# A change to a kernel

A Trainium2 kernel in raw Bass. Each change is traced through the code before it is run; then its result is given, and at the end why.

## The inputs

From the reference program:

~~~python
kernel_name = 'mk_dlrm_tower_d1_rec_r8_75e179'
~~~

The reference program's inputs, by name, type and shape:

~~~text
dense_ctx: float32 [2048, 16]
ids: int32 [2048, 40]
tbl_0: float32 [12500, 32]
tbl_1: float32 [125000, 32]
tbl_2: float32 [1000, 32]
tbl_3: float32 [1000, 32]
tbl_4: float32 [1250, 32]
tbl_5: float32 [1250, 32]
tbl_6: float32 [125000, 32]
tbl_7: float32 [1250, 32]
tbl_8: float32 [1250, 32]
tbl_9: float32 [1250, 32]
tbl_10: float32 [1250, 32]
tbl_11: float32 [12500, 32]
tbl_12: float32 [1000, 32]
tbl_13: float32 [1250, 32]
tbl_14: float32 [125000, 32]
tbl_15: float32 [1250, 32]
tbl_16: float32 [1250, 32]
tbl_17: float32 [1000, 32]
tbl_18: float32 [1250, 32]
tbl_19: float32 [1000, 32]
tbl_20: float32 [12500, 32]
tbl_21: float32 [12500, 32]
tbl_22: float32 [125000, 32]
tbl_23: float32 [12500, 32]
tbl_24: float32 [1000, 32]
tbl_25: float32 [1250, 32]
tbl_26: float32 [1250, 32]
tbl_27: float32 [125000, 32]
tbl_28: float32 [125000, 32]
tbl_29: float32 [12500, 32]
tbl_30: float32 [125000, 32]
tbl_31: float32 [1250, 32]
tbl_32: float32 [1000, 32]
tbl_33: float32 [1000, 32]
tbl_34: float32 [1000, 32]
tbl_35: float32 [1000, 32]
tbl_36: float32 [1000, 32]
tbl_37: float32 [1000, 32]
tbl_38: float32 [1000, 32]
tbl_39: float32 [1000, 32]
W_top1: float32 [32, 512]
b_top1: float32 [512]
W_top2: float32 [512, 256]
b_top2: float32 [256]
W_top3: float32 [256, 1]
L0_rec_W: float32 [780, 32, 32]
L0_rec_dense_w: float32 [780, 16]
L0_rec_dense_b: float32 [16]
L0_rec_gamma: float32 [16]
L0_rec_beta: float32 [16]
~~~

## The kernel

This version passes the check below. Parts that the changes do not touch are left out, as marked.

~~~python
import concourse.bass as bass
import concourse.mybir as mybir
from concourse.alu_op_type import AluOpType as ALU
from contextlib import ExitStack
F32 = mybir.dt.float32
I32 = mybir.dt.int32
BF16 = mybir.dt.bfloat16
FP16 = mybir.dt.float16
ACT = mybir.ActivationFunctionType
AX = mybir.AxisListType
FIELDS, EMB, DENSE, BATCH = 40, 32, 16, 2048
LN_EPS = 1e-3
SLOTS = 4
GROUPS = FIELDS // SLOTS
CB = 512
BT = CB // 128
CHUNKS = BATCH // CB
HID1, HID2 = 512, 256
M1, M2 = HID1 // 128, HID2 // 128
ROW = SLOTS * EMB
PICK_P = 128
PICKED = ((2, 3, 12, 17), (19, 24, 32, 33), (34, 35, 36, 37))
PG = len(PICKED)
GATHERED = (38, 39, 4, 5, 7, 8, 9, 10, 13, 15, 16, 18, 25, 26, 31, 0, 11, 20, 21, 23, 29, 1, 6, 14, 22, 27, 28, 30)
FIELD_AT = [f for g in PICKED for f in g] + list(GATHERED)
PICK_V = [[10 if f in (4, 5) else 8 for f in g] for g in PICKED]
V_AT = [[sum(v[:r]) for r in range(SLOTS)] for v in PICK_V]
V_SUM = [sum(v) for v in PICK_V]
STAGE_AT = [sum(V_SUM[:g]) * EMB for g in range(PG + 1)]
PARTS = 3
PAIRS = []
for _s in range(GROUPS):
# ... lines 33 to 35 left out
NP = len(PAIRS)
NH = 2 * NP
FIRST = [min(n for n, p in enumerate(PAIRS) if s in p[1:]) for s in range(GROUPS)]
DIAG = (((0, 1), (0, 2), (1, 3)), ((3, 0), (2, 1), (2, 3)))
W_START = [SLOTS * EMB * sum(1 if p[0] == "full" else 2 for p in PAIRS[:n]) for n in range(NP + 1)]
W_COLS = W_START[-1]
W_CUTS = [0] + [W_START[FIRST[s]] for s in (2, 4, 6, 8)] + [W_COLS]
T_RING = 3
U_RING = 6
X_RING = 12
X_COLS = 16
HOT_LEAD = 2
HOT_RING = 4
STAGE_SLOT = 3
assert STAGE_AT[-1] <= (X_RING - STAGE_SLOT) * BT * ROW
TURNS = CB // 32
COLS_AT = {FIRST[s] - 3: s for s in range(PG, GROUPS)}
PICK_AT = {11: (0, 0), 12: (0, 1), 13: (0, 2), 14: (0, 3), 26: (1, 0), 27: (1, 1), 29: (1, 2), 30: (1, 3),
           44: (2, 0), 45: (2, 1), 47: (2, 2), 48: (2, 3)}
PIECES = list(PICK_AT.values())
OWN_PICKS = {0: [(2, 0), (2, 1)], 1: [(2, 2), (2, 3)]}
OWN_HOTS = {(0, 0): [(2, 0)], (0, 1): [(2, 1)], (1, 0): [(2, 2)], (1, 1): [(2, 3)]}
DW_EARLY = 4 * 8
def piece_blocks(g, k):
    return [v for v in (2 * k, 2 * k + 1) if v < max(PICK_V[g])]
MLP_KINDS = [("rows", 0), ("turn", 0)] + [("layer1", m) for m in range(M1)] + [("layer2", m) for m in range(M2)] \
    + [("layer3", 0)]
MLP_STEPS = len(MLP_KINDS)
MLP_PLACES = ((2,), (15,), (16,), (17,), (18,), (19,), (20, 21, 22, 23), (36, 37, 38, 39), (41, 42))
MLP_NEEDS = {"turn": 0, "layer1": 1, "layer2": 1 + M1, "layer3": MLP_STEPS - 2}
LN_OPS, ROOT_OP = 10, 5
LN_AT = {3 + n + (1 if n > ROOT_OP else 0): n for n in range(LN_OPS)}
ROOT_AT = 3 + ROOT_OP + 1
def block_no(c, g, v):
    at = [(gg, vv) for gg, k in PIECES for vv in piece_blocks(gg, k)]
    return c * len(at) + at.index((g, v))
BLOCKS = sum(len(piece_blocks(*piece)) for piece in PIECES)
def by_vector(c, v):
    return c == 0 or v % 2 == 0
def hots_made(c, g, v, vector):
    n = block_no(c, g, v) + 1
    first = min(n, BLOCKS)
    rest = [by_vector(1, vv) for gg, k in PIECES for vv in piece_blocks(gg, k)]
    later = sum(rest[i % BLOCKS] == vector for i in range(max(n - BLOCKS, 0)))
    return (first if vector else 0) + later
def side_uses():
    out = [("pick", 0, 0), ("pick", 0, 1)]
    for c in range(CHUNKS):
        for p in range(NP):
            if c == 0 and p in OWN_PICKS:
                out += [("pick", 0, g) for g, k in OWN_PICKS[p] if k == 0]
            if c > 0:
                out += [("mlp", c - 1, n) for n, places in enumerate(MLP_PLACES) if places[0] == p]
            if c + 1 < CHUNKS and p in PICK_AT and PICK_AT[p][1] == 0:
                out.append(("pick", c + 1, PICK_AT[p][0]))
    return out
SIDE = side_uses()
def tower(nc, ids, pick_ids, wide_scratch, pick_tables, iota, base_rows, dense_ctx, table, w_pairs, dense_w, dense_b, gamma, beta, eye, group_sum,
          w1, b1, w2, b2, w3, out):
    ctx = ExitStack()
    with ctx:
        def sb(name, shape, dt=F32):
            return ctx.enter_context(nc.sbuf_tensor(name, shape, dt))
        def sem(name):
            return ctx.enter_context(nc.semaphore(name))
        index = sb("index", [128, GROUPS - PG, CHUNKS, TURNS], I32)
        base = sb("base", [128, GROUPS - PG])
        x_rows = sb("x_rows", [128, X_RING, TURNS, EMB])
        x_cols = sb("x_cols", [128, X_COLS, CB])
        w_sb = sb("w_sb", [128, W_COLS])
        parts = [sb(f"parts{g}", [PICK_P, PARTS, V_SUM[g] * EMB], BF16) for g in range(PG)]
        wide = sb("wide", [PICK_P, 2, SLOTS, CB], FP16)
        hot = sb("hot", [PICK_P, HOT_RING, SLOTS, CB], BF16)
        iota_sb = sb("iota_sb", [PICK_P, 2, 18])
        dw = sb("dw", [128, NH * 2, DENSE])
        u = sb("u", [128, U_RING, 2, CB])
        ident = sb("ident", [128, 128])
# ... lines 113 to 137 left out
        hid2 = sb("hid2", [128, M2, CB])
        y_row = sb("y_row", [1, CB])
        stage = x_rows[0:PICK_P, STAGE_SLOT:, :, :].rearrange("p a b n -> p (a b n)")
        tables_sb = [stage[:, STAGE_AT[g]:STAGE_AT[g + 1]] for g in range(PG)]
        t_ps = ctx.enter_context(nc.psum_tensor("t_ps", [128, T_RING, 2, CB], F32))
        side_ps = ctx.enter_context(nc.psum_tensor("side_ps", [128, CB], F32))
        h_ps = ctx.enter_context(nc.psum_tensor("h_ps", [128, CB], F32))
        def last_ps(n):
            return t_ps[:, n // 2 % T_RING, n % 2, :]
        index_in = [sem(f"index_in{i}") for i in range(2)]
        gathered = [[sem(f"gathered{i}_{s}") for s in range(PG, GROUPS)] for i in range(2)]
        ids_cast, iota_in = sem("ids_cast"), sem("iota_in")
        table_in = [sem(f"table_in{g}") for g in range(PG)]
        wide_in = [sem(f"wide_in{i}") for i in range(2)]
        part_high, part_rest, part_mid, part_low = sem("part_high"), sem("part_rest"), sem("part_mid"), sem("part_low")
        hot_dve, hot_square, hot_act, hot_used = sem("hot_dve"), sem("hot_square"), sem("hot_act"), sem("hot_used")
# ... lines 154 to 166 left out
        def half_no(c, p, half):
            return c * NH + 2 * p + half + 1
        def pair_no(c, p):
            return c * NP + p + 1
        def group_no(c, s):
            return c * PG + s + 1 if s < PG else c * (GROUPS - PG) + s - PG + 1
        def group_ok(s):
            return pick_ok if s < PG else cols_ok
        def mlp_no(c, n):
            return c * MLP_STEPS + n + 1
        def half_of(g, half):
            cut = V_AT[g][2] * EMB
            return slice(half * cut, cut if half == 0 else V_SUM[g] * EMB)
        def x_of(c, s):
            return (c * GROUPS + s) % X_COLS
        def ring_of(c, s):
            return (group_no(c, s) - 1) % X_RING
        @block.gpsimd
        def _(pool):
            pool.dma_start(wide_scratch, pick_ids).then_inc(ids_cast, 16)
            for c in range(CHUNKS):
                for s in range(PG, GROUPS):
                    if (c, s) == (0, PG):
                        pool.wait_ge(index_ok, 1)
                    if (c, s) == (0, PG + 1):
                        pool.wait_ge(index_ok, GROUPS - PG)
                    if (c, s) == (0, PG + STAGE_SLOT):
                        pool.wait_ge(part_low, 2 * PG)
                    if group_no(c, s) > X_RING:
                        pool.wait_ge(cols_ok, group_no(c, s) - X_RING)
                    for n in range(TURNS):
                        pool.indirect_dma_start(
                            x_rows[:, ring_of(c, s), n, :], None, table,
                            bass.IndirectOffsetOnAxis(ap=index[:, s - PG, c, n:n + 1], axis=0),
                        ).then_inc(gathered[c % 2][s - PG], 16)
        @block.sync
        def _(sp):
            def load_wide(c, g):
                n = c * PG + g
                if n >= 2:
                    cc, gg = divmod(n - 2, PG)
                    last = max(PICK_V[gg]) - 1
                    sp.wait_ge(hot_dve, hots_made(cc, gg, last, True))
                    if cc > 0:
                        sp.wait_ge(hot_act, hots_made(cc, gg, last, False))
                sp.dma_start(wide[:, n % 2, :, :].rearrange("p r n -> p (r n)"),
                             wide_scratch[n:n + 1, :].to_broadcast([PICK_P, SLOTS * CB])).then_inc(wide_in[n % 2], 16)
            sp.dma_start(index[:, 0, :, :], ids[:, 0, :, :]).then_inc(index_in[0], 16)
            sp.dma_start(base[:, :], base_rows).then_inc(index_in[0], 16)
            sp.dma_start(index[:, 1:, :, :], ids[:, 1:, :, :]).then_inc(index_in[1], 16)
            def load_table(g):
                sp.dma_start(tables_sb[g], pick_tables[:, STAGE_AT[g]:STAGE_AT[g + 1]]).then_inc(table_in[g], 16)
            def load_w(i):
                sp.dma_start(w_sb[:, W_CUTS[i]:W_CUTS[i + 1]], w_pairs[:, W_CUTS[i]:W_CUTS[i + 1]]).then_inc(w_in[i], 16)
            def load_dw(tiles, landed):
                for k in range(SLOTS):
                    src = dense_w[k:k + 1, tiles]
                    sp.dma_start(dw[k * EMB:(k + 1) * EMB, tiles, :],
                                 src.to_broadcast([EMB, src.shape[1], DENSE])).then_inc(landed, 16)
            load_table(0)
            sp.dma_start(iota_sb[:, :, :], iota).then_inc(iota_in, 16)
            sp.wait_ge(ids_cast, 16)
            load_wide(0, 0)
            load_table(1)
            load_wide(0, 1)
            load_w(0)
            load_dw(slice(0, DW_EARLY), dw_in)
            load_table(2)
            load_wide(0, 2)
            load_w(1)
            sp.dma_start(ident[:, :], eye).then_inc(ident_in, 16)
            load_w(2)
            load_dw(slice(DW_EARLY, None), dw_late_in)
            for i in range(3, len(W_CUTS) - 1):
                load_w(i)
            for dst, src in small:
                sp.dma_start(dst, src).then_inc(small_in, 16)
            for c in range(1, CHUNKS):
                for g in range(PG):
                    load_wide(c, g)
        @block.scalar
        def _(act):
            def cols_out(c, s):
                act.wait_ge(hot_used, block_no(c, s, max(PICK_V[s]) - 1) + 1)
                if c * GROUPS + s >= X_COLS:
                    act.wait_ge(u_ok, half_no((c * GROUPS + s - X_COLS) // GROUPS, NP - 1, 1))
                nc.scalar.activation(x_cols[:, x_of(c, s), :], side_ps[:, :], ACT.Copy).then_inc(pick_ok, 1)
            def split_high(g, half):
                act.wait_ge(table_in[g], 16)
                nc.scalar.activation(parts[g][:, 0, half_of(g, half)], tables_sb[g][:, half_of(g, half)], ACT.Copy)\
                  .then_inc(part_high, 1)
            def split_mid(g, half):
                act.wait_ge(part_rest, 2 * g + half + 1)
                nc.scalar.activation(parts[g][:, 1, half_of(g, half)], tables_sb[g][:, half_of(g, half)], ACT.Copy)\
                  .then_inc(part_mid, 1)
            def hots(c, g, v):
                n = block_no(c, g, v)
                if v <= 1:
                    act.wait_ge(wide_in[(c * PG + g) % 2], 16 * ((c * PG + g) // 2 + 1))
                if n >= HOT_RING:
                    act.wait_ge(hot_used, n - HOT_RING + 1)
                for half in (0, 1):
                    if v >= PICK_V[g][2 * half]:
                        continue
                    column = v + (8 if PICK_V[g][2 * half] == 10 else 0)
                    op = nc.scalar.activation(hot[:, n % HOT_RING, 2 * half:2 * half + 2, :],
                                              wide[:, (c * PG + g) % 2, 2 * half:2 * half + 2, :], ACT.Square,
                                              bias=iota_sb[:, 1, column:column + 1])
                op.then_inc(hot_square, 1)
                act.wait_ge(hot_square, hots_made(c, g, v, False))
                used = slice(0 if v < PICK_V[g][0] else 2, SLOTS)
                nc.scalar.activation(hot[:, n % HOT_RING, used, :], hot[:, n % HOT_RING, used, :], ACT.Relu,
                                     bias=1.0, scale=-1.0).then_inc(hot_act, 1)
            def sums_out(c):
                act.wait_ge(summed, pair_no(c, NP - 1))
                if c >= 1:
                    act.wait_ge(mlp_mm, mlp_no(c - 1, 0))
                nc.scalar.activation(h_sums[:, :], h_ps[:, :], ACT.Copy).then_inc(h_out, 1)
            def load_dense(c):
                if c >= 1:
                    act.wait_ge(mlp_mm, mlp_no(c - 1, 1))
                act.dma_start(z_rows[:, :, DENSE:2 * DENSE], dense_ctx[c].rearrange("(b p) n -> p b n", p=128))\
                   .then_inc(dense_in, 16)
            def norm_root(c):
                act.wait_ge(ln_op, c * LN_OPS + ROOT_OP + 1)
                nc.scalar.activation(ln_root[:, :], ln_ve[:, :], ACT.Sqrt).then_inc(root, 1)
            def mlp_step(c, n, ps):
                kind, m = MLP_KINDS[n]
                act.wait_ge(mlp_mm, mlp_no(c, n))
                if kind == "rows":
                    op = nc.scalar.activation(h_rows[:, :, :], ps[:, 0:BT * DENSE]
                                              .rearrange("p (b d) -> p b d", d=DENSE), ACT.Copy)
                elif kind == "turn":
                    op = nc.scalar.activation(z_cols[:, :], ps[0:2 * DENSE, :], ACT.Copy)
                elif kind == "layer1":
                    op = nc.scalar.activation(hid1[:, m, :], ps, ACT.Relu, bias=b1_sb[:, m:m + 1])
                elif kind == "layer2":
                    op = nc.scalar.activation(hid2[:, m, :], ps, ACT.Relu, bias=b2_sb[:, m:m + 1])
                else:
                    if c >= 1:
                        act.wait_ge(y_out, 16 * c)
                    op = nc.scalar.activation(y_row[:, :], ps[0:1, :], ACT.Copy)
                op.then_inc(mlp_act, 1)
                if kind == "layer3":
                    act.wait_ge(mlp_act, mlp_no(c, n))
                    act.dma_start(out[c:c + 1, :], y_row[:, :]).then_inc(y_out, 16)
            act.wait_ge(iota_in, 16)
            for g in range(PG):
                for half in (0, 1):
# ... lines 316 to 321 left out
            for c in range(CHUNKS):
                for p in range(NP):
                    if c == 0 and p in OWN_PICKS:
                        for g, k in OWN_PICKS[p]:
                            if k == (max(PICK_V[g]) - 1) // 2:
                                cols_out(0, g)
                    if c > 0:
                        if p == 1:
                            act.wait_ge(small_in, 16 * len(small))
                            sums_out(c - 1)
                            load_dense(c - 1)
                        if p == ROOT_AT:
                            norm_root(c - 1)
                        for n, places in enumerate(MLP_PLACES):
                            if p == places[-1]:
                                mlp_step(c - 1, n, side_ps[:, :])
                    if c + 1 < CHUNKS:
                        if p in PICK_AT and PICK_AT[p] == (PICK_AT[p][0], (max(PICK_V[PICK_AT[p][0]]) - 1) // 2):
                            cols_out(c + 1, PICK_AT[p][0])
                        if p + HOT_LEAD in PICK_AT:
                            g, k = PICK_AT[p + HOT_LEAD]
                            for v in piece_blocks(g, k):
                                if not by_vector(c + 1, v):
                                    hots(c + 1, g, v)
            sums_out(CHUNKS - 1)
            load_dense(CHUNKS - 1)
            for n in range(MLP_STEPS):
                mlp_step(CHUNKS - 1, n, last_ps(n))
                if n == 0:
                    norm_root(CHUNKS - 1)
            act.wait_ge(y_out, 16 * CHUNKS)
        @block.vector
        def _(dve):
            def multiply(c, p, half):
                kind, a, b = PAIRS[p]
                n = half_no(c, p, half) - 1
                dve.wait_ge(t_ok, n + 1)
                if p == 0 or max(a, b) > max(PAIRS[p - 1][1:]):
                    dve.wait_ge(group_ok(max(a, b)), group_no(c, max(a, b)))
                if n >= U_RING:
                    dve.wait_ge(summed, (n - U_RING) // 2 + 1)
                g = x_of(c, b if kind == "full" or half else a)
                nc.vector.tensor_tensor(u[:, n % U_RING], t_ps[:, n % T_RING],
                                        x_cols[:, g:g + 1, :].to_broadcast([128, 2, CB]), ALU.mult).then_inc(u_ok, 1)
            def cols(c, s):
                dve.wait_ge(gathered[c % 2][s - PG], 16 * TURNS * (c // 2 + 1))
                nc.vector.transpose(x_cols[:, x_of(c, s), :], x_rows[:, ring_of(c, s), :, :].rearrange("p n e -> p (n e)"))\
                  .then_inc(cols_ok, 1)
            def over_rows(ap):
                return ap.unsqueeze(1).to_broadcast([128, BT, DENSE])
            def over_dense(ap):
                return ap.unsqueeze(2).to_broadcast([128, BT, DENSE])
            def norm_op(c, n):
# ... lines 375 to 397 left out
                else:
                    op = nc.vector.tensor_tensor(z_rows[:, :, 0:DENSE], ln_g[:, :, :], over_rows(beta_b[:, :]), ALU.add)
                op.then_inc(ln_op, 1)
            def split_rest(g, half):
                dve.wait_ge(part_high, 2 * g + half + 1)
                nc.vector.tensor_tensor(tables_sb[g][:, half_of(g, half)], tables_sb[g][:, half_of(g, half)],
                                        parts[g][:, 0, half_of(g, half)], ALU.subtract).then_inc(part_rest, 1)
            def split_low(g, half):
                dve.wait_ge(part_mid, 2 * g + half + 1)
                nc.vector.tensor_tensor(parts[g][:, 2, half_of(g, half)], tables_sb[g][:, half_of(g, half)],
                                        parts[g][:, 1, half_of(g, half)], ALU.subtract).then_inc(part_low, 1)
            def hots(c, g, v):
                n = block_no(c, g, v)
                if v <= 1:
                    dve.wait_ge(wide_in[(c * PG + g) % 2], 16 * ((c * PG + g) // 2 + 1))
                if n >= HOT_RING:
                    dve.wait_ge(hot_used, n - HOT_RING + 1)
                if len(set(PICK_V[g])) == 1:
                    op = nc.vector.tensor_scalar(hot[:, n % HOT_RING, :, :], wide[:, (c * PG + g) % 2, :, :],
                                                 iota_sb[:, 0, v:v + 1], None, ALU.is_equal)
                else:
                    for half in (0, 1):
                        if v >= PICK_V[g][2 * half]:
                            continue
                        column = v + (8 if PICK_V[g][2 * half] == 10 else 0)
                        op = nc.vector.tensor_scalar(hot[:, n % HOT_RING, 2 * half:2 * half + 2, :],
                                                     wide[:, (c * PG + g) % 2, 2 * half:2 * half + 2, :],
                                                     iota_sb[:, 0, column:column + 1], None, ALU.is_equal)
                op.then_inc(hot_dve, 1)
            def field_rows(g):
                dve.wait_ge(index_in[min(g, 1)], 32 if g == 0 else 16)
                nc.vector.tensor_scalar(index[:, g, :, :], index[:, g, :, :], base[:, g:g + 1], None, ALU.add)\
                  .then_inc(index_ok, 1)
            for g in range(GROUPS - PG):
                field_rows(g)
            nc.vector.memset(h_ps[:, :], 0.0).then_inc(memset_ok, 1)
            nc.vector.memset(ones[:, :], 1.0).then_inc(memset_ok, 1)
            nc.vector.memset(ln_ve[:, :], 1.0).then_inc(memset_ok, 1)
            split_rest(0, 0)
            split_rest(0, 1)
            split_low(0, 0)
            split_low(0, 1)
            dve.wait_ge(iota_in, 16)
            for g in (0, 1):
                for v in range(max(PICK_V[g])):
                    hots(0, g, v)
                    if v in (2, 3, 4, 5):
                        (split_rest if v < 4 else split_low)(g + 1, v % 2)
            for c in range(CHUNKS):
                for p in range(NP):
                    for half in (0, 1):
                        multiply(c, p, half)
                        if c == 0:
                            for g, k in OWN_HOTS.get((p, half), []):
                                for v in piece_blocks(g, k):
                                    hots(0, g, v)
                    if p in COLS_AT:
                        cols(c, COLS_AT[p])
                    if c + 1 < CHUNKS and p + HOT_LEAD + 1 in PICK_AT:
                        g, k = PICK_AT[p + HOT_LEAD + 1]
                        for v in piece_blocks(g, k):
                            if by_vector(c + 1, v):
                                hots(c + 1, g, v)
                    if c > 0 and p in LN_AT:
                        if LN_AT[p] == 0:
                            dve.wait_ge(small_in, 16 * len(small))
                        norm_op(c - 1, LN_AT[p])
            for n in range(LN_OPS):
                norm_op(CHUNKS - 1, n)
        @block.tensor
        def _(pe):
            def side_free(use):
                at = SIDE.index(use)
                if at > 0:
                    kind, c, n = SIDE[at - 1]
                    if kind == "pick":
                        pe.wait_ge(pick_ok, group_no(c, n))
                    else:
                        pe.wait_ge(mlp_act, mlp_no(c, n))
            def pick(c, g, v):
                n = block_no(c, g, v)
                if by_vector(c, v):
                    pe.wait_ge(hot_dve, hots_made(c, g, v, True))
                else:
                    pe.wait_ge(hot_act, hots_made(c, g, v, False))
                for part in range(PARTS):
                    for r in range(SLOTS):
                        if v < PICK_V[g][r]:
                            at = (V_AT[g][r] + v) * EMB
                            last = nc.tensor.matmul(side_ps[r * EMB:(r + 1) * EMB, :], parts[g][:, part, at:at + EMB],
                                                    hot[:, n % HOT_RING, r, :], start=v == 0 and part == 0,
                                                    stop=v == PICK_V[g][r] - 1 and part == PARTS - 1)
                last.then_inc(hot_used, 1)
            def pick_piece(c, g, k):
                if k == 0:
                    side_free(("pick", c, g))
                for v in piece_blocks(g, k):
                    pick(c, g, v)
            def products(c, p, half):
                kind, a, b = PAIRS[p]
                n = half_no(c, p, half) - 1
                if n >= T_RING:
                    pe.wait_ge(u_ok, n - T_RING + 1)
                at = W_START[p]
                for i in range(2):
                    if kind == "full":
                        r = 2 * half + i
                        rows = slice(r * EMB, (r + 1) * EMB)
                        last = nc.tensor.matmul(t_ps[:, n % T_RING, i, :], w_sb[rows, at:at + ROW],
                                                x_cols[rows, x_of(c, a), :], start=True, stop=True)
                    else:
                        rows = slice(2 * i * EMB, 2 * (i + 1) * EMB)
                        w = at + half * ROW
                        last = nc.tensor.matmul(t_ps[:, n % T_RING, i, :], w_sb[rows, w:w + ROW],
                                                x_cols[rows, x_of(c, b if half else a), :], start=True, stop=True)
                last.then_inc(t_ok, 1)
            def sums(c, p):
                for half in (0, 1):
                    n = half_no(c, p, half) - 1
                    pe.wait_ge(u_ok, n + 1)
                    for i in range(2):
                        r = 2 * half + i
                        last = nc.tensor.matmul(h_ps[32 * r:32 * r + DENSE, :], dw[:, 4 * p + r, :],
                                                u[:, n % U_RING, i, :], start=p == 0, stop=p == NP - 1)
                last.then_inc(summed, 1)
            def mlp_step(c, n, ps, share=0, shares=1):
                kind, m = MLP_KINDS[n]
                if n >= 1 and share == 0:
                    pe.wait_ge(mlp_act, mlp_no(c, MLP_NEEDS[kind]))
                if kind == "rows":
                    pe.wait_ge(h_out, c + 1)
                    for bt in range(BT):
                        dst = ps[:, bt * DENSE:(bt + 1) * DENSE]
                        nc.tensor.matmul(dst, h_sums[:, bt * 128:(bt + 1) * 128], gsum[:, :], start=True, stop=False)
                        last = nc.tensor.matmul(dst, ones[:, :], db_row[:, :], start=False, stop=True)
                elif kind == "turn":
                    pe.wait_ge(ln_op, (c + 1) * LN_OPS)
                    pe.wait_ge(dense_in, 16 * (c + 1))
                    for bt in range(BT):
                        last = nc.tensor.transpose(ps[0:2 * DENSE, bt * 128:(bt + 1) * 128], z_rows[:, bt, :], ident[:, :])
                elif kind == "layer1":
                    last = nc.tensor.matmul(ps, w1_sb[:, m * 128:(m + 1) * 128], z_cols[:, :], start=True, stop=True)
                elif kind == "layer2":
                    for k in range(share * M1 // shares, (share + 1) * M1 // shares):
                        last = nc.tensor.matmul(ps, w2_sb[:, k, m * 128:(m + 1) * 128], hid1[:, k, :],
                                                start=k == 0, stop=k == M1 - 1)
                else:
                    for k in range(share * M2 // shares, (share + 1) * M2 // shares):
                        last = nc.tensor.matmul(ps[0:1, :], w3_sb[:, k:k + 1], hid2[:, k, :],
                                                start=k == 0, stop=k == M2 - 1)
                if share == shares - 1:
                    last.then_inc(mlp_mm, 1)
            for g in (0, 1):
                pe.wait_ge(part_low, 2 * (g + 1))
                for k in range(-(-max(PICK_V[g]) // 2)):
                    pick_piece(0, g, k)
            pe.wait_ge(memset_ok, 3)
            pe.wait_ge(pick_ok, group_no(0, 1))
            for c in range(CHUNKS):
                for p in range(NP):
                    if p == 0 or max(PAIRS[p][1:]) > max(PAIRS[p - 1][1:]):
                        pe.wait_ge(group_ok(max(PAIRS[p][1:])), group_no(c, max(PAIRS[p][1:])))
                    for i, at in enumerate(W_CUTS[:-1]):
                        if c == 0 and at == W_START[p]:
# ... lines 562 to 564 left out
                    if c > 0:
                        for n, places in enumerate(MLP_PLACES):
                            if p in places:
                                if p == places[0]:
                                    side_free(("mlp", c - 1, n))
                                mlp_step(c - 1, n, side_ps[:, :], places.index(p), len(places))
                    if c == 0 and p in OWN_PICKS:
                        for g, k in OWN_PICKS[p]:
                            if k == 0:
                                pe.wait_ge(part_low, 2 * (g + 1))
                            pick_piece(0, g, k)
                    if c + 1 < CHUNKS and p in PICK_AT:
                        pick_piece(c + 1, *PICK_AT[p])
                    if p > 0:
                        if c == 0 and p == 1:
                            pe.wait_ge(dw_in, 16 * SLOTS)
                        if c == 0 and 4 * (p - 1) == DW_EARLY:
                            pe.wait_ge(dw_late_in, 16 * SLOTS)
                        if c > 0 and p == 1:
                            pe.wait_ge(h_out, c)
                        sums(c, p - 1)
                    elif c > 0:
                        sums(c - 1, NP - 1)
                        if c == 1:
                            pe.wait_ge(small_in, 16 * len(small))
                            pe.wait_ge(ident_in, 16)
            sums(CHUNKS - 1, NP - 1)
            for n in range(MLP_STEPS):
                mlp_step(CHUNKS - 1, n, last_ps(n))
def kernel(**inputs):
# ... lines 595 to 597 left out
    arr = {k: np.asarray(v) for k, v in inputs.items()}
    w_in, dense_in = arr["L0_rec_W"], arr["L0_rec_dense_w"]
    w_pairs = np.zeros((SLOTS, EMB, W_COLS), np.float32)
    dense_w = np.zeros((SLOTS, NH * 2, DENSE), np.float32)
    def place(at, tile, fi, fj, r, s):
        lo, hi = min(fi, fj), max(fi, fj)
        pair = lo * (FIELDS - 1) - lo * (lo - 1) // 2 + hi - lo - 1
        w_pairs[r, :, at + s * EMB:at + (s + 1) * EMB] = w_in[pair] if fi < fj else w_in[pair].T
        dense_w[s, tile] = dense_in[pair]
# ... lines 607 to 617 left out
    all_rows = np.concatenate([arr[f"tbl_{f}"] for f in GATHERED])
    begins = np.cumsum([0] + [len(arr[f"tbl_{f}"]) for f in GATHERED[:-1]]).astype(np.int32)
    base = np.repeat(begins.reshape(GROUPS - PG, SLOTS).T, 32, axis=0).astype(np.float32)
    ids = arr["ids"].reshape(CHUNKS, TURNS, 32, FIELDS)[:, :, :, list(GATHERED)].reshape(CHUNKS, TURNS, 32, GROUPS - PG, SLOTS)
    ids = ids.transpose(4, 2, 3, 0, 1).reshape(128, GROUPS - PG, CHUNKS, TURNS)
    pick_tables = np.zeros((PICK_P, STAGE_AT[-1]), np.float32)
    for g, fields in enumerate(PICKED):
        for r, f in enumerate(fields):
            at, table = STAGE_AT[g] + V_AT[g][r] * EMB, arr[f"tbl_{f}"]
            padded = np.zeros((PICK_P * PICK_V[g][r], EMB), np.float32)
            padded[:len(table)] = table
            pick_tables[:, at:at + PICK_V[g][r] * EMB] = padded.reshape(PICK_P, -1)
    rows = np.concatenate([v * np.arange(PICK_P)[:, None] + np.arange(v)[None, :] for v in (8, 10)], axis=1)
    data = {
        "ids": ids,
        "pick_ids": arr["ids"][:, [f for g in PICKED for f in g]].reshape(CHUNKS, CB, PG, SLOTS).transpose(0, 2, 3, 1)
        .reshape(CHUNKS * PG, SLOTS * CB),
        "pick_tables": pick_tables,
        "iota": np.stack([rows, -rows], axis=1).astype(np.float32),
# ... lines 637 to 645 left out
        "group_sum": np.tile(np.eye(32, DENSE, dtype=np.float32), (SLOTS, 1)),
# ... lines 647 to 654 left out
    for name, a in data.items():
        arrays[f"in_{name}"] = np.ascontiguousarray(a)
        aps[name] = nc.dram_tensor(f"in_{name}", a.shape, mybir.dt.from_np(a.dtype), kind="ExternalInput").ap()
    out = nc.dram_tensor("out", (CHUNKS, CB), F32, kind="ExternalOutput").ap()
    wide_scratch = nc.dram_tensor("wide_scratch", (CHUNKS * PG, SLOTS * CB), FP16).ap()
# ... lines 660 to 665 left out
~~~

## The check

Each version is built for the chip and then run in the instruction-level simulator with its race detector on. The run must end, and the outputs must be finite and agree with the reference within bounds. A version can fail by a data race, a semaphore race, a deadlock, NaN or inf, wrong values, a read of memory that it has not written, or a refusal by the build. The simulator fills memory that was never written with NaN and refuses most reads of bytes that still belong to an earlier tile.

## Change 1, to the kernel above

~~~diff
--- before.py
+++ after.py
@@ -23,10 +23,8 @@
 PG = len(PICKED)
 GATHERED = (38, 39, 4, 5, 7, 8, 9, 10, 13, 15, 16, 18, 25, 26, 31, 0, 11, 20, 21, 23, 29, 1, 6, 14, 22, 27, 28, 30)
 FIELD_AT = [f for g in PICKED for f in g] + list(GATHERED)
-PICK_V = [[10 if f in (4, 5) else 8 for f in g] for g in PICKED]
-V_AT = [[sum(v[:r]) for r in range(SLOTS)] for v in PICK_V]
-V_SUM = [sum(v) for v in PICK_V]
-STAGE_AT = [sum(V_SUM[:g]) * EMB for g in range(PG + 1)]
+PICK_V = 8
+PART = SLOTS * PICK_V * EMB
 PARTS = 3
 PAIRS = []
 for _s in range(GROUPS):
@@ -47,35 +45,31 @@
 HOT_LEAD = 2
 HOT_RING = 4
 STAGE_SLOT = 3
-assert STAGE_AT[-1] <= (X_RING - STAGE_SLOT) * BT * ROW
+assert PG * PART <= (X_RING - STAGE_SLOT) * BT * ROW
 TURNS = CB // 32
 COLS_AT = {FIRST[s] - 3: s for s in range(PG, GROUPS)}
-PICK_AT = {11: (0, 0), 12: (0, 1), 13: (0, 2), 14: (0, 3), 26: (1, 0), 27: (1, 1), 29: (1, 2), 30: (1, 3),
-           44: (2, 0), 45: (2, 1), 47: (2, 2), 48: (2, 3)}
+PICK_AT = {p: (g, v) for g, at in enumerate((3, 29, 39)) for v, p in enumerate([*range(at, at + 4), *range(at + 5, at + 9)])}
 PIECES = list(PICK_AT.values())
-OWN_PICKS = {0: [(2, 0), (2, 1)], 1: [(2, 2), (2, 3)]}
-OWN_HOTS = {(0, 0): [(2, 0)], (0, 1): [(2, 1)], (1, 0): [(2, 2)], (1, 1): [(2, 3)]}
+OWN_PICKS = {0: [(2, 0), (2, 1), (2, 2), (2, 3)], 1: [(2, 4), (2, 5), (2, 6), (2, 7)]}
+OWN_HOTS = {(0, 0): [(2, 0), (2, 1)], (0, 1): [(2, 2), (2, 3)], (1, 0): [(2, 4), (2, 5)], (1, 1): [(2, 6), (2, 7)]}
 DW_EARLY = 4 * 8
-def piece_blocks(g, k):
-    return [v for v in (2 * k, 2 * k + 1) if v < max(PICK_V[g])]
 MLP_KINDS = [("rows", 0), ("turn", 0)] + [("layer1", m) for m in range(M1)] + [("layer2", m) for m in range(M2)] \
     + [("layer3", 0)]
 MLP_STEPS = len(MLP_KINDS)
-MLP_PLACES = ((2,), (15,), (16,), (17,), (18,), (19,), (20, 21, 22, 23), (36, 37, 38, 39), (41, 42))
+MLP_PLACES = ((2,), (15,), (16,), (17,), (18,), (19,), (20, 21, 22, 23), (24, 25, 26, 27), (28,))
 MLP_NEEDS = {"turn": 0, "layer1": 1, "layer2": 1 + M1, "layer3": MLP_STEPS - 2}
 LN_OPS, ROOT_OP = 10, 5
 LN_AT = {3 + n + (1 if n > ROOT_OP else 0): n for n in range(LN_OPS)}
 ROOT_AT = 3 + ROOT_OP + 1
 def block_no(c, g, v):
-    at = [(gg, vv) for gg, k in PIECES for vv in piece_blocks(gg, k)]
-    return c * len(at) + at.index((g, v))
-BLOCKS = sum(len(piece_blocks(*piece)) for piece in PIECES)
+    return c * BLOCKS + PIECES.index((g, v))
+BLOCKS = len(PIECES)
 def by_vector(c, v):
     return c == 0 or v % 2 == 0
 def hots_made(c, g, v, vector):
     n = block_no(c, g, v) + 1
     first = min(n, BLOCKS)
-    rest = [by_vector(1, vv) for gg, k in PIECES for vv in piece_blocks(gg, k)]
+    rest = [by_vector(1, vv) for gg, vv in PIECES]
     later = sum(rest[i % BLOCKS] == vector for i in range(max(n - BLOCKS, 0)))
     return (first if vector else 0) + later
 def side_uses():
@@ -83,7 +77,7 @@
     for c in range(CHUNKS):
         for p in range(NP):
             if c == 0 and p in OWN_PICKS:
-                out += [("pick", 0, g) for g, k in OWN_PICKS[p] if k == 0]
+                out += [("pick", 0, g) for g, v in OWN_PICKS[p] if v == 0]
             if c > 0:
                 out += [("mlp", c - 1, n) for n, places in enumerate(MLP_PLACES) if places[0] == p]
             if c + 1 < CHUNKS and p in PICK_AT and PICK_AT[p][1] == 0:
@@ -103,10 +97,10 @@
         x_rows = sb("x_rows", [128, X_RING, TURNS, EMB])
         x_cols = sb("x_cols", [128, X_COLS, CB])
         w_sb = sb("w_sb", [128, W_COLS])
-        parts = [sb(f"parts{g}", [PICK_P, PARTS, V_SUM[g] * EMB], BF16) for g in range(PG)]
+        parts = [sb(f"parts{g}", [PICK_P, PARTS, PART], BF16) for g in range(PG)]
         wide = sb("wide", [PICK_P, 2, SLOTS, CB], FP16)
         hot = sb("hot", [PICK_P, HOT_RING, SLOTS, CB], BF16)
-        iota_sb = sb("iota_sb", [PICK_P, 2, 18])
+        iota_sb = sb("iota_sb", [PICK_P, 2, PICK_V])
         dw = sb("dw", [128, NH * 2, DENSE])
         u = sb("u", [128, U_RING, 2, CB])
         ident = sb("ident", [128, 128])
@@ -138,7 +132,7 @@
         hid2 = sb("hid2", [128, M2, CB])
         y_row = sb("y_row", [1, CB])
         stage = x_rows[0:PICK_P, STAGE_SLOT:, :, :].rearrange("p a b n -> p (a b n)")
-        tables_sb = [stage[:, STAGE_AT[g]:STAGE_AT[g + 1]] for g in range(PG)]
+        tables_sb = [stage[:, g * PART:(g + 1) * PART] for g in range(PG)]
         t_ps = ctx.enter_context(nc.psum_tensor("t_ps", [128, T_RING, 2, CB], F32))
         side_ps = ctx.enter_context(nc.psum_tensor("side_ps", [128, CB], F32))
         h_ps = ctx.enter_context(nc.psum_tensor("h_ps", [128, CB], F32))
@@ -174,9 +168,8 @@
             return pick_ok if s < PG else cols_ok
         def mlp_no(c, n):
             return c * MLP_STEPS + n + 1
-        def half_of(g, half):
-            cut = V_AT[g][2] * EMB
-            return slice(half * cut, cut if half == 0 else V_SUM[g] * EMB)
+        def half_of(half):
+            return slice(half * PART // 2, (half + 1) * PART // 2)
         def x_of(c, s):
             return (c * GROUPS + s) % X_COLS
         def ring_of(c, s):
@@ -205,17 +198,16 @@
                 n = c * PG + g
                 if n >= 2:
                     cc, gg = divmod(n - 2, PG)
-                    last = max(PICK_V[gg]) - 1
-                    sp.wait_ge(hot_dve, hots_made(cc, gg, last, True))
+                    sp.wait_ge(hot_dve, hots_made(cc, gg, PICK_V - 1, True))
                     if cc > 0:
-                        sp.wait_ge(hot_act, hots_made(cc, gg, last, False))
+                        sp.wait_ge(hot_act, hots_made(cc, gg, PICK_V - 1, False))
                 sp.dma_start(wide[:, n % 2, :, :].rearrange("p r n -> p (r n)"),
                              wide_scratch[n:n + 1, :].to_broadcast([PICK_P, SLOTS * CB])).then_inc(wide_in[n % 2], 16)
             sp.dma_start(index[:, 0, :, :], ids[:, 0, :, :]).then_inc(index_in[0], 16)
             sp.dma_start(base[:, :], base_rows).then_inc(index_in[0], 16)
             sp.dma_start(index[:, 1:, :, :], ids[:, 1:, :, :]).then_inc(index_in[1], 16)
             def load_table(g):
-                sp.dma_start(tables_sb[g], pick_tables[:, STAGE_AT[g]:STAGE_AT[g + 1]]).then_inc(table_in[g], 16)
+                sp.dma_start(tables_sb[g], pick_tables[:, g * PART:(g + 1) * PART]).then_inc(table_in[g], 16)
             def load_w(i):
                 sp.dma_start(w_sb[:, W_CUTS[i]:W_CUTS[i + 1]], w_pairs[:, W_CUTS[i]:W_CUTS[i + 1]]).then_inc(w_in[i], 16)
             def load_dw(tiles, landed):
@@ -247,17 +239,17 @@
         @block.scalar
         def _(act):
             def cols_out(c, s):
-                act.wait_ge(hot_used, block_no(c, s, max(PICK_V[s]) - 1) + 1)
+                act.wait_ge(hot_used, block_no(c, s, PICK_V - 1) + 1)
                 if c * GROUPS + s >= X_COLS:
                     act.wait_ge(u_ok, half_no((c * GROUPS + s - X_COLS) // GROUPS, NP - 1, 1))
                 nc.scalar.activation(x_cols[:, x_of(c, s), :], side_ps[:, :], ACT.Copy).then_inc(pick_ok, 1)
             def split_high(g, half):
                 act.wait_ge(table_in[g], 16)
-                nc.scalar.activation(parts[g][:, 0, half_of(g, half)], tables_sb[g][:, half_of(g, half)], ACT.Copy)\
+                nc.scalar.activation(parts[g][:, 0, half_of(half)], tables_sb[g][:, half_of(half)], ACT.Copy)\
                   .then_inc(part_high, 1)
             def split_mid(g, half):
                 act.wait_ge(part_rest, 2 * g + half + 1)
-                nc.scalar.activation(parts[g][:, 1, half_of(g, half)], tables_sb[g][:, half_of(g, half)], ACT.Copy)\
+                nc.scalar.activation(parts[g][:, 1, half_of(half)], tables_sb[g][:, half_of(half)], ACT.Copy)\
                   .then_inc(part_mid, 1)
             def hots(c, g, v):
                 n = block_no(c, g, v)
@@ -265,17 +257,10 @@
                     act.wait_ge(wide_in[(c * PG + g) % 2], 16 * ((c * PG + g) // 2 + 1))
                 if n >= HOT_RING:
                     act.wait_ge(hot_used, n - HOT_RING + 1)
-                for half in (0, 1):
-                    if v >= PICK_V[g][2 * half]:
-                        continue
-                    column = v + (8 if PICK_V[g][2 * half] == 10 else 0)
-                    op = nc.scalar.activation(hot[:, n % HOT_RING, 2 * half:2 * half + 2, :],
-                                              wide[:, (c * PG + g) % 2, 2 * half:2 * half + 2, :], ACT.Square,
-                                              bias=iota_sb[:, 1, column:column + 1])
-                op.then_inc(hot_square, 1)
+                nc.scalar.activation(hot[:, n % HOT_RING, :, :], wide[:, (c * PG + g) % 2, :, :], ACT.Square,
+                                     bias=iota_sb[:, 1, v:v + 1]).then_inc(hot_square, 1)
                 act.wait_ge(hot_square, hots_made(c, g, v, False))
-                used = slice(0 if v < PICK_V[g][0] else 2, SLOTS)
-                nc.scalar.activation(hot[:, n % HOT_RING, used, :], hot[:, n % HOT_RING, used, :], ACT.Relu,
+                nc.scalar.activation(hot[:, n % HOT_RING, :, :], hot[:, n % HOT_RING, :, :], ACT.Relu,
                                      bias=1.0, scale=-1.0).then_inc(hot_act, 1)
             def sums_out(c):
                 act.wait_ge(summed, pair_no(c, NP - 1))
@@ -322,8 +307,8 @@
             for c in range(CHUNKS):
                 for p in range(NP):
                     if c == 0 and p in OWN_PICKS:
-                        for g, k in OWN_PICKS[p]:
-                            if k == (max(PICK_V[g]) - 1) // 2:
+                        for g, v in OWN_PICKS[p]:
+                            if v == PICK_V - 1:
                                 cols_out(0, g)
                     if c > 0:
                         if p == 1:
@@ -336,13 +321,10 @@
                             if p == places[-1]:
                                 mlp_step(c - 1, n, side_ps[:, :])
                     if c + 1 < CHUNKS:
-                        if p in PICK_AT and PICK_AT[p] == (PICK_AT[p][0], (max(PICK_V[PICK_AT[p][0]]) - 1) // 2):
+                        if p in PICK_AT and PICK_AT[p][1] == PICK_V - 1:
                             cols_out(c + 1, PICK_AT[p][0])
-                        if p + HOT_LEAD in PICK_AT:
-                            g, k = PICK_AT[p + HOT_LEAD]
-                            for v in piece_blocks(g, k):
-                                if not by_vector(c + 1, v):
-                                    hots(c + 1, g, v)
+                        if p + HOT_LEAD in PICK_AT and not by_vector(c + 1, PICK_AT[p + HOT_LEAD][1]):
+                            hots(c + 1, *PICK_AT[p + HOT_LEAD])
             sums_out(CHUNKS - 1)
             load_dense(CHUNKS - 1)
             for n in range(MLP_STEPS):
@@ -400,30 +382,20 @@
                 op.then_inc(ln_op, 1)
             def split_rest(g, half):
                 dve.wait_ge(part_high, 2 * g + half + 1)
-                nc.vector.tensor_tensor(tables_sb[g][:, half_of(g, half)], tables_sb[g][:, half_of(g, half)],
-                                        parts[g][:, 0, half_of(g, half)], ALU.subtract).then_inc(part_rest, 1)
+                nc.vector.tensor_tensor(tables_sb[g][:, half_of(half)], tables_sb[g][:, half_of(half)],
+                                        parts[g][:, 0, half_of(half)], ALU.subtract).then_inc(part_rest, 1)
             def split_low(g, half):
                 dve.wait_ge(part_mid, 2 * g + half + 1)
-                nc.vector.tensor_tensor(parts[g][:, 2, half_of(g, half)], tables_sb[g][:, half_of(g, half)],
-                                        parts[g][:, 1, half_of(g, half)], ALU.subtract).then_inc(part_low, 1)
+                nc.vector.tensor_tensor(parts[g][:, 2, half_of(half)], tables_sb[g][:, half_of(half)],
+                                        parts[g][:, 1, half_of(half)], ALU.subtract).then_inc(part_low, 1)
             def hots(c, g, v):
                 n = block_no(c, g, v)
                 if v <= 1:
                     dve.wait_ge(wide_in[(c * PG + g) % 2], 16 * ((c * PG + g) // 2 + 1))
                 if n >= HOT_RING:
                     dve.wait_ge(hot_used, n - HOT_RING + 1)
-                if len(set(PICK_V[g])) == 1:
-                    op = nc.vector.tensor_scalar(hot[:, n % HOT_RING, :, :], wide[:, (c * PG + g) % 2, :, :],
-                                                 iota_sb[:, 0, v:v + 1], None, ALU.is_equal)
-                else:
-                    for half in (0, 1):
-                        if v >= PICK_V[g][2 * half]:
-                            continue
-                        column = v + (8 if PICK_V[g][2 * half] == 10 else 0)
-                        op = nc.vector.tensor_scalar(hot[:, n % HOT_RING, 2 * half:2 * half + 2, :],
-                                                     wide[:, (c * PG + g) % 2, 2 * half:2 * half + 2, :],
-                                                     iota_sb[:, 0, column:column + 1], None, ALU.is_equal)
-                op.then_inc(hot_dve, 1)
+                nc.vector.tensor_scalar(hot[:, n % HOT_RING, :, :], wide[:, (c * PG + g) % 2, :, :],
+                                        iota_sb[:, 0, v:v + 1], None, ALU.is_equal).then_inc(hot_dve, 1)
             def field_rows(g):
                 dve.wait_ge(index_in[min(g, 1)], 32 if g == 0 else 16)
                 nc.vector.tensor_scalar(index[:, g, :, :], index[:, g, :, :], base[:, g:g + 1], None, ALU.add)\
@@ -439,7 +411,7 @@
             split_low(0, 1)
             dve.wait_ge(iota_in, 16)
             for g in (0, 1):
-                for v in range(max(PICK_V[g])):
+                for v in range(PICK_V):
                     hots(0, g, v)
                     if v in (2, 3, 4, 5):
                         (split_rest if v < 4 else split_low)(g + 1, v % 2)
@@ -448,16 +420,12 @@
                     for half in (0, 1):
                         multiply(c, p, half)
                         if c == 0:
-                            for g, k in OWN_HOTS.get((p, half), []):
-                                for v in piece_blocks(g, k):
-                                    hots(0, g, v)
+                            for g, v in OWN_HOTS.get((p, half), []):
+                                hots(0, g, v)
                     if p in COLS_AT:
                         cols(c, COLS_AT[p])
-                    if c + 1 < CHUNKS and p + HOT_LEAD + 1 in PICK_AT:
-                        g, k = PICK_AT[p + HOT_LEAD + 1]
-                        for v in piece_blocks(g, k):
-                            if by_vector(c + 1, v):
-                                hots(c + 1, g, v)
+                    if c + 1 < CHUNKS and p + HOT_LEAD + 1 in PICK_AT and by_vector(c + 1, PICK_AT[p + HOT_LEAD + 1][1]):
+                        hots(c + 1, *PICK_AT[p + HOT_LEAD + 1])
                     if c > 0 and p in LN_AT:
                         if LN_AT[p] == 0:
                             dve.wait_ge(small_in, 16 * len(small))
@@ -475,6 +443,8 @@
                     else:
                         pe.wait_ge(mlp_act, mlp_no(c, n))
             def pick(c, g, v):
+                if v == 0:
+                    side_free(("pick", c, g))
                 n = block_no(c, g, v)
                 if by_vector(c, v):
                     pe.wait_ge(hot_dve, hots_made(c, g, v, True))
@@ -482,17 +452,11 @@
                     pe.wait_ge(hot_act, hots_made(c, g, v, False))
                 for part in range(PARTS):
                     for r in range(SLOTS):
-                        if v < PICK_V[g][r]:
-                            at = (V_AT[g][r] + v) * EMB
-                            last = nc.tensor.matmul(side_ps[r * EMB:(r + 1) * EMB, :], parts[g][:, part, at:at + EMB],
-                                                    hot[:, n % HOT_RING, r, :], start=v == 0 and part == 0,
-                                                    stop=v == PICK_V[g][r] - 1 and part == PARTS - 1)
+                        at = (PICK_V * r + v) * EMB
+                        last = nc.tensor.matmul(side_ps[r * EMB:(r + 1) * EMB, :], parts[g][:, part, at:at + EMB],
+                                                hot[:, n % HOT_RING, r, :], start=v == 0 and part == 0,
+                                                stop=v == PICK_V - 1 and part == PARTS - 1)
                 last.then_inc(hot_used, 1)
-            def pick_piece(c, g, k):
-                if k == 0:
-                    side_free(("pick", c, g))
-                for v in piece_blocks(g, k):
-                    pick(c, g, v)
             def products(c, p, half):
                 kind, a, b = PAIRS[p]
                 n = half_no(c, p, half) - 1
@@ -549,8 +513,8 @@
                     last.then_inc(mlp_mm, 1)
             for g in (0, 1):
                 pe.wait_ge(part_low, 2 * (g + 1))
-                for k in range(-(-max(PICK_V[g]) // 2)):
-                    pick_piece(0, g, k)
+                for v in range(PICK_V):
+                    pick(0, g, v)
             pe.wait_ge(memset_ok, 3)
             pe.wait_ge(pick_ok, group_no(0, 1))
             for c in range(CHUNKS):
@@ -569,12 +533,12 @@
                                     side_free(("mlp", c - 1, n))
                                 mlp_step(c - 1, n, side_ps[:, :], places.index(p), len(places))
                     if c == 0 and p in OWN_PICKS:
-                        for g, k in OWN_PICKS[p]:
-                            if k == 0:
+                        for g, v in OWN_PICKS[p]:
+                            if v == 0:
                                 pe.wait_ge(part_low, 2 * (g + 1))
-                            pick_piece(0, g, k)
+                            pick(0, g, v)
                     if c + 1 < CHUNKS and p in PICK_AT:
-                        pick_piece(c + 1, *PICK_AT[p])
+                        pick(c + 1, *PICK_AT[p])
                     if p > 0:
                         if c == 0 and p == 1:
                             pe.wait_ge(dw_in, 16 * SLOTS)
@@ -620,14 +584,14 @@
     base = np.repeat(begins.reshape(GROUPS - PG, SLOTS).T, 32, axis=0).astype(np.float32)
     ids = arr["ids"].reshape(CHUNKS, TURNS, 32, FIELDS)[:, :, :, list(GATHERED)].reshape(CHUNKS, TURNS, 32, GROUPS - PG, SLOTS)
     ids = ids.transpose(4, 2, 3, 0, 1).reshape(128, GROUPS - PG, CHUNKS, TURNS)
-    pick_tables = np.zeros((PICK_P, STAGE_AT[-1]), np.float32)
+    pick_tables = np.zeros((PICK_P, PG * PART), np.float32)
     for g, fields in enumerate(PICKED):
         for r, f in enumerate(fields):
-            at, table = STAGE_AT[g] + V_AT[g][r] * EMB, arr[f"tbl_{f}"]
-            padded = np.zeros((PICK_P * PICK_V[g][r], EMB), np.float32)
+            at, table = (g * SLOTS + r) * PICK_V * EMB, arr[f"tbl_{f}"]
+            padded = np.zeros((PICK_P * PICK_V, EMB), np.float32)
             padded[:len(table)] = table
-            pick_tables[:, at:at + PICK_V[g][r] * EMB] = padded.reshape(PICK_P, -1)
-    rows = np.concatenate([v * np.arange(PICK_P)[:, None] + np.arange(v)[None, :] for v in (8, 10)], axis=1)
+            pick_tables[:, at:at + PICK_V * EMB] = padded.reshape(PICK_P, -1)
+    rows = PICK_V * np.arange(PICK_P)[:, None] + np.arange(PICK_V)[None, :]
     data = {
         "ids": ids,
         "pick_ids": arr["ids"][:, [f for g in PICKED for f in g]].reshape(CHUNKS, CB, PG, SLOTS).transpose(0, 2, 3, 1)
~~~

### Trace

1. The diff, hunk by hunk:
- Constants: `PICK_V` becomes the scalar 8 and `PART = SLOTS * PICK_V * EMB` = 1024. `V_AT`, `V_SUM` and `STAGE_AT` go.
- Schedule: `PICK_AT`, `OWN_PICKS` and `OWN_HOTS` now hold single blocks v. `piece_blocks` goes. The last two `MLP_PLACES` become (24..27) and (28).
- Counting: `block_no`, `BLOCKS`, `hots_made` and `side_uses` follow the new pieces.
- Buffers: `parts`, `tables_sb` and `half_of` are re-expressed through `PART`, and `iota_sb` through `PICK_V`.
- SP: `load_wide` waits and `load_table` slices.
- ACT: `cols_out` wait, split slices, `hots` as one Square and one Relu, new call sites.
- DVE: split slices, `hots` as one `tensor_scalar`, new call sites.
- PE: `pick` calls `side_free` itself at v == 0. The guard on v is gone, and the call sites change.
- Host: `pick_tables` and `rows` shapes.

2. Shapes. `PICKED` contains neither field 4 nor field 5, so the old `PICK_V[g]` was [8, 8, 8, 8] in every group, `V_SUM` was 32 and `STAGE_AT` was 0, 1024, 2048, 3072. The new slices `g * PART` give the same numbers. The assert reads 3072 <= 9 * 4 * 128 = 4608. `half_of` gives 0:512 and 512:1024, as `V_AT[g][2] * EMB` = 512 did. `iota_sb` shrinks to [128, 2, 8], and `np.stack([rows, -rows], axis=1)` gives (128, 2, 8). Nothing differs here.

3. Do the single-op `hots` bodies keep legal operands? On DVE the branch for equal sizes was already the one taken: `tensor_scalar` from FP16 `wide` to BF16 `hot`, both SBUF, with a [128, 1] fp32 pointer scalar. On ACT, two Squares over slots 0:2 and 2:4 become one over all four with bias `iota_sb[:, 1, v:v + 1]`. Before, `column` was also v, so the values are equal. The increment of `hot_square` now follows the one op that writes all four slots. No fault in these bodies.

4. Piece positions. `enumerate((3, 29, 39))` gives group 0 at p = 3, 4, 5, 6, 8, 9, 10, 11; group 1 at 29..32 and 34..37; group 2 at 39..42 and 44..47. `PIECES` is (0,0)..(0,7), (1,0)..(1,7), (2,0)..(2,7), and `BLOCKS` = 24. Hence chunk 0 group 2 has n = 16..23 and `block_no(1, 0, 0)` = 24.

5. Is `side_ps` shared safely? For c > 0 the PE uses it for MLP step 0 at p = 2, picks 3..11, MLP steps 15..28, picks 29..37, picks 39..47. No two uses interleave. `SIDE` lists them in that order, and `side_free` waits on the preceding user through `pick_ok` or `mlp_act`. For c == 0 the own picks sit at p = 0 and 1, ahead of p = 3. This closes by the waits of `side_free`, as the MLP steps and the picks have separate places, in agreement with `side_uses`.

6. Does the earlier `cols_out` overwrite a live `x_cols` slot? Chunk 1 group 0 takes slot 10, which chunk 0 (slots 0..9) never uses. Chunk 2 group 0 takes 20 % 16 = 4, while chunk 1 uses 10..15 and 0..3. The guard `act.wait_ge(u_ok, half_no((20 - 16) // 10, NP - 1, 1))` covers chunk 0's reads. Chunk 3 group 0 takes slot 14, and its guard names chunk 1. Closed by that wait.

7. Does the ring of four hold in the steady state? DVE makes block (c+1, g, v) at P - 3, where P is its PE place, and waits for the block four earlier. Inside a group, and from group 1 to group 2, that block sits at P - 5: (0,4) at 8 against (0,0) at 3, and (2,0) at 39 against (1,4) at 34. DVE has by then consumed the products of P - 3, which lie past the pick at P - 5 on the PE. No cycle arises there.

8. What happens at the seam between chunk 0's own blocks and chunk 1's first block? The earliest piece is now p = 3, so DVE's lookahead of `HOT_LEAD + 1` = 3 starts at p = 0. DVE in program order:
- Prologue: `hots(0, 0, v)` and `hots(0, 1, v)` for v = 0..7, making n = 0..15. `hot_dve` = 16.
- c = 0, p = 0, half 0: multiply, then `OWN_HOTS[(0, 0)]` = (2,0), (2,1), n = 16, 17.
- half 1: multiply, then (2,2), (2,3), n = 18, 19. `hot_dve` = 20.
- Still p = 0: `0 + 2 + 1 = 3 in PICK_AT`, `PICK_AT[3]` = (0, 0), and `by_vector(1, 0)` is true since 0 % 2 == 0. So `hots(1, 0, 0)` runs, n = 24.
- Only at p = 1 come (2,4)..(2,7), n = 20..23.

9. Waits inside `hots(1, 0, 0)`. First `wide_in[3 % 2]` >= 16 * 2 = 32: `load_wide(1, 0)` has n = 3 and waits for `hots_made(0, 1, 7, True)` = 16, which is already met, so it lands. Next `if n >= HOT_RING: dve.wait_ge(hot_used, n - HOT_RING + 1)`, which is `hot_used` >= 21.

10. Who can bring `hot_used` to 21? Only `last.then_inc(hot_used, 1)` in `pick`. The PE prologue gives 16. `OWN_PICKS[0]` gives (2,0)..(2,3), reaching 20. The 21st is `pick(0, 2, 4)` at p = 1, which begins with `pe.wait_ge(hot_dve, hots_made(0, 2, 4, True))`; `block_no` = 20, so the threshold is 21. `hot_dve` stands at 20, and the instruction that would make it 21 is DVE's `hots(0, 2, 4)` at p = 1, queued behind the wait for `hot_used` >= 21.

11. Is there an escape? ACT's `hots` increments `hot_act`, not `hot_dve`, and PE picks are in the fixed order n = 20, then 21. `by_vector(0, v)` is always true, so no chunk 0 block comes from ACT. DVE waits on PE and PE waits on DVE on every schedule. Before the change, the first lookahead fired at p = 11 - 3 = 8, after all own blocks, so the seam never met this wait.

12. Other engines: ACT at c = 0, p = 1 runs `cols_out(0, 2)`, which waits `hot_used` >= 24 and stops too. Pool and SP cannot help: neither increments `hot_dve` or `hot_used`. Part of the PE loop is left out (lines 562 to 564), seemingly a weight wait and `products`. Whatever it holds, the printed waits at 21 stand. `norm_op` is partly left out and is reached only for c > 0.

13. Could another fault be met earlier? Up to p = 0 the order of hots, splits and picks is the old one for groups 0 and 1, block by block, with the same thresholds. Slot n % 4 = 0 for n = 24 is never written, because the wait comes first. No race or wrong value precedes the stop. The forecast is a circular wait between DVE at `hots(1, 0, 0)` and PE at `pick(0, 2, 4)` in chunk 0, certain on every schedule.

Verdict before the run: it deadlocks (chance of passing: 2 in 100).

### Result

The version deadlocked.

~~~text
DeadlockException: Deadlock detected!
simulate(): machine quiescent with 49 timeline(s) still parked — deadlock:
  core 0 I-1456: parked on SemWait { wait: SyncWait { sync_type: semaphore, id: 127, ant_name: Some("hot_dve"), wait_mode: sem_ge_imm, wait_value: Some(24), wait_reg: None }, receive_overhead_ns: 0 }
  core 0 I-1510: parked on SemWait { wait: SyncWait { sync_type: semaphore, id: 130, ant_name: Some("hot_used"), wait_mode: sem_ge_imm, wait_value: Some(24), wait_reg: None }, receive_overhead_ns: 8 }
  core 0 I-1895: parked on SemWait { wait: SyncWait { sync_type: semaphore, id: 130, ant_name: Some("hot_used"), wait_mode: sem_ge_imm, wait_value: Some(21), wait_reg: None }, receive_overhead_ns: 7 }
[cut]
~~~

## Trying a fix

Steps 8 to 10 found this. `hot_used` 21 is DVE's `hots(1, 0, 0)`; `hot_used` 24 is ACT's `cols_out(0, 2)`; `hot_dve` 24 fits SP's `load_wide(1, 1)`. PE's line is likely cut off. Starting `PICK_AT` at 4 puts that lookahead after `OWN_HOTS[(1, 1)]`.

~~~diff
--- before.py
+++ after.py
@@ -49,5 +49,5 @@
 TURNS = CB // 32
 COLS_AT = {FIRST[s] - 3: s for s in range(PG, GROUPS)}
-PICK_AT = {p: (g, v) for g, at in enumerate((3, 29, 39)) for v, p in enumerate([*range(at, at + 4), *range(at + 5, at + 9)])}
+PICK_AT = {p: (g, v) for g, at in enumerate((4, 29, 39)) for v, p in enumerate([*range(at, at + 4), *range(at + 5, at + 9)])}
 PIECES = list(PICK_AT.values())
 OWN_PICKS = {0: [(2, 0), (2, 1), (2, 2), (2, 3)], 1: [(2, 4), (2, 5), (2, 6), (2, 7)]}
~~~

DVE then builds blocks 20 to 23 at p = 1 before `hots(1, 0, 0)`, so PE can raise `hot_used` to 21. Group 0 ends at p = 12, before the MLP step at 15, and its spacing and the block order stay. The shifted ACT and DVE lookaheads must still meet the norm steps; traced through p = 13, they do. A second hidden fault in the new schedule is the remaining risk, judged small. Chance of passing: 93 in 100.

The patched version passed the check.

The pass confirms that the cycle is gone and that the run met no second fault in the moved schedule; the patched version was not run on a chip. The patch cures the fault and adds no wait. It gives up one place of the change's early start, for group 0 of each later chunk. Moving the rest of `OWN_PICKS` and `OWN_HOTS` to p = 0 would be another place to mend; no run tested that.

## Why change 1 failed

The rule comes from the code: a ring slot's wait must not stand on the producer's queue ahead of the instruction that lets the slot's consumer advance. Before the change, the late start of `PICK_AT` kept every own block ahead of the first looked-ahead one. The Trainium skill (Debugging Trainium Hangs) lists unsatisfiable semaphore waits as a cause of hangs, so a chip would hang too (not run).

The trace in hindsight. The forecast of a deadlock was right, and steps 8 to 11 decide it. Step 7 says "DVE makes block (c+1, g, v) at P - 3"; that holds only for even v, since odd blocks go to Scalar at P - 2. Step 13's "is never written" holds for block 24's own write, not for slot 0, which blocks 0, 4, 8, 12 and 16 wrote. Step 12 guesses at the left-out Tensor lines ("seemingly a weight wait and `products`"); the verdict did not need them. Step 12 did not name Sync's stop at `load_wide(1, 1)`. The result settles that no earlier failure stopped the run.

To carry over. When a software-pipelined schedule is moved earlier, walk the seam with the prologue: for the first looked-ahead block, check that its ring wait can be met by consumers that need nothing issued behind that wait on the same queue.
